# A change to a kernel

A Trainium2 kernel in raw Bass. Each change is traced through the code before it is run; then its result is given, and at the end why.

## The inputs

The reference program's inputs, by name, type and shape:

~~~text
L0_attn_x: float32 [4, 2048, 256]
L0_attn_qkv_w: float32 [256, 768]
L0_attn_qkv_b: float32 [768]
L0_attn_out_w: float32 [256, 256]
L0_attn_out_b: float32 [256]
L0_ffn_gate_w: float32 [16, 256]
L0_ffn_gate_bias: float32 [16]
L0_ffn_w1: float32 [16, 192, 256]
L0_ffn_w2: float32 [16, 256, 192]
L0_ffn_w3: float32 [16, 192, 256]
L0_ffn_ws1: float32 [192, 256]
L0_ffn_ws2: float32 [256, 192]
L0_ffn_ws3: float32 [192, 256]
L0_c: float32 [4, 256]
L0_wmod: float32 [256, 1536]
~~~

## The kernel

This version passes the check below. Parts that the changes do not touch are left out, as marked.

~~~python
from contextlib import ExitStack
import numpy as np
import concourse.bass as bass
from concourse import mybir
F32 = mybir.dt.float32
I32 = mybir.dt.int32
U32 = mybir.dt.uint32
BF16 = mybir.dt.bfloat16
ALU = mybir.AluOpType
ACT = mybir.ActivationFunctionType
AX = mybir.AxisListType
B, T, D, H, HD = 4, 2048, 256, 16, 16
N = B * T
NT = N // 128
E, I, G = 16, 192, 4
NE = E + 1
TOPK = 4
PARTS = 2
FIRST = (0, 32)
TILES = (32, 32)
MT = max(TILES)
NI = tuple(n * TOPK + E - 1 for n in TILES)
BIG = 1e30
EPS = 1e-5
class Queues:
    ENGINES = ("sync", "tensor", "vector", "scalar", "gpsimd")
    def __init__(self, nc, ctx):
        self.nc, self.ctx = nc, ctx
        self.q = {e: [] for e in self.ENGINES}
        self.sem, self.count = {}, {}
    def add(self, engine, fn, after=(), mark=None, dma=False):
        if mark is not None:
            if mark not in self.sem:
                self.sem[mark] = self.ctx.enter_context(self.nc.semaphore(mark))
                self.count[mark] = 0
            self.count[mark] += 16 if dma else 1
        flat = [x for t in after if t is not None for x in ([t] if isinstance(t[0], str) else t)]
        self.q[engine].append((fn, tuple(flat), mark, 16 if dma else 1))
        return None if mark is None else (mark, self.count[mark])
    def everything(self):
        return list(self.count.items())
    def pause(self, engine, tokens):
        self.q[engine].append((None, tuple(tokens), None, 0))
    def play(self, engine, eng):
        seen = {}
        for fn, after, mark, inc in self.q[engine]:
            for name, value in after:
                if seen.get(name, 0) < value:
                    eng.wait_ge(self.sem[name], value)
                    seen[name] = value
            if fn is None:
                continue
            ins = fn(eng)
            if mark is not None:
                ins.then_inc(self.sem[mark], inc)
class Arena:
    def __init__(self, nc, start):
        self.nc, self.at, self.n = nc, start, 0
    def __call__(self, name, shape, dt):
        size = int(np.prod(shape[1:])) * (2 if dt == BF16 else 4)
        size = (size + 31) // 32 * 32
        t = self.nc.alloc_sbuf_tensor_at(name, shape, dt, offset=self.at)
        self.at += size
        return t
def program(nc, x, wqk, wv, bqk, bv, wo, ob, gw, gbias, w13, w2, cT, wmod, ropec, ropes, consts, fconst, out):
    def scratch(name, shape, dt=F32):
        return nc.dram_tensor(name, shape, dt, kind="Internal").ap()
# ... lines 68 to 76 left out
    with ExitStack() as ctx:
        Q = Queues(nc, ctx)
        PB = ctx.enter_context(nc.psum_tensor("PB", [128, 8, 512], F32))
        A = Arena(nc, (int(nc.sbuf_base) + 31) // 32 * 32)
# ... lines 81 to 118 left out
        def load(dst, src, mark, after=()):
            return Q.add("sync", lambda e: e.dma_start(dst, src), after=after, mark=mark, dma=True)
# ... lines 121 to 126 left out
        def load_x(c):
            tx[c] = load(xt[:, c % 2], xch[c], f"l_x{c % 2}", [x_free[c % 2]])
# ... lines 129 to 191 left out
        now = {}
        def p_norm(c):
            s = c % 2
            for i in range(4):
                t = Q.add("vector", lambda e, i=i: e.bn_stats(st6[:, s, i, :], xt[:, s, i, :]), after=[tx[c]], mark="ln")
            for i in range(4):
                t = Q.add("vector", lambda e, i=i: e.bn_aggr(mv[:, s, i, :], st6[:, s, i, :]), after=[t], mark="ln")
            t = Q.add("vector", lambda e: e.tensor_scalar(ve[:, s, :], mv[:, s, :, 1], EPS, None, ALU.add), after=[t], mark="ln")
            now["rs", c] = Q.add("gpsimd", lambda e: e.tensor_tensor(rstd[:, s, :], ve[:, s, :], mhalf[:, :], ALU.pow),
                                 after=[t, t_k], mark="rs")
        def p_rows(c):
            s, b = c % 2, c // 4
            for i in range(4):
# ... lines 205 to 221 left out
        def p_qkv(c):
            s, b, tok = c % 2, c // 4, (c % 4) * 512
            th = now["hT", c]
            for z in (0, 1):
                tq = []
                for m in (2 * z, 2 * z + 1):
                    for f in (0, 1):
                        t = Q.add("tensor", lambda e, m=m, f=f: e.matmul(
                            PB[:, 2 + m, :], wqk_s[:, f, 128 * m:128 * m + 128], hT[:, s, f, :], start=f == 0, stop=f == 1),
                            after=[th, t_w, qk_free[m], t_gate], mark="qk")
                    tq.append(t)
                lo, hi = 2 + 2 * z, 3 + 2 * z
                C, S = rC[:, tok:tok + 512], rS[:, tok:tok + 512]
                def rot(dst, bank, tab):
                    return lambda e: e.scalar_tensor_tensor(out=dst, in0=PB[:, bank, :], scalar=bqk_s[:, bank - 2:bank - 1],
                                                            in1=tab, op0=ALU.add, op1=ALU.mult)
                for half, (tl, th_, op) in enumerate(((C, S, ALU.subtract), (S, C, ALU.add))):
                    Q.add("vector", rot(ta[:, half], lo, tl), after=[tq[0], ro[half]], mark="rot")
                    t = Q.add("vector", rot(tb[:, half], hi, th_), after=[tq[1]], mark="rot")
                    ro[half] = Q.add("gpsimd", lambda e, half=half, z=z, op=op: e.tensor_tensor(
                        r[:, s, 2 * z + half, :], ta[:, half], tb[:, half], op), after=[t, r_free[s]], mark="rsum")
                qk_free[2 * z] = qk_free[2 * z + 1] = t
# ... lines 244 to 259 left out
            now["r", c] = ro[1]
        def p_hi(c):
            s = c % 2
            t = Q.add("scalar", lambda e: e.activation(pt[:, s, 0], r[:, s], ACT.Copy), after=[now["r", c], pt_free[s]], mark="p_hi")
            r_free[s] = now["rest", c] = Q.add("gpsimd", lambda e: e.tensor_tensor(pe_[:, s], r[:, s], pt[:, s, 0], ALU.subtract),
                                               after=[t, pe_free[s]], mark="p_rest")
        def p_lo(c):
            s, b, tok = c % 2, c // 4, (c % 4) * 512
            t = Q.add("scalar", lambda e: e.activation(pt[:, s, 1], pe_[:, s], ACT.Copy), after=[now["rest", c]], mark="p_mid")
            t = pe_free[s] = Q.add("vector", lambda e: e.tensor_tensor(pt[:, s, 2], pe_[:, s], pt[:, s, 1], ALU.subtract),
                                   after=[t], mark="p_lo")
            for z in (0, 1):
                for k in range(3):
                    for half in (0, 1):
                        dst = parts_d[b, :, z, k, 8 * half:8 * half + 8, tok:tok + 512]
                        pt_free[s] = Q.add("sync", lambda e, k=k, z=z, half=half, dst=dst: e.dma_start(
                            dst, pt[:, s, k, 2 * z + half, :]), after=[t], mark=f"w_p{s}", dma=True)
        stages = (p_norm, p_rows, p_qkv, p_hi, p_lo)
        for it in range(16 + len(stages) - 1):
            for d in reversed(range(len(stages))):
                if 0 <= it - d < 16:
                    stages[d](it - d)
        done_p = Q.everything()
        A.at = phase_start
        L = A("L", [128, NT, 16], F32)
        sidu = A("sidu", [128, NT, 4], U32)
        wts = A("wts", [128, NT, 4], F32)
        tile_e = [A(f"tile_e{p}", [1, NI[p] + 1], I32) for p in range(PARTS)]
        gw_s = A("gw_s", [128, 2, 16], F32)
        gbB = A("gbB", [128, 16], F32)
        FC = MT + NI[0] + 1 + 1 + 2 * E
        fc_s = A("fc_s", [128, FC], F32)
        osb = A("osb", [128, 2, 512], F32)
        d16 = A("d16", [128, 2, 16], F32)
        r16 = A("r16", [128, 2, 16], F32)
        rden = A("rden", [128, 2, 512], F32)
        mx = A("mx", [128, 4, 16, 4], F32)
        nm = A("nm", [128, 4, 16], F32)
        nh = A("nh", [16, 2, 2, 128], BF16)
        XI = 5
# ... lines 300 to 302 left out
        lT = A("lT", [128, 2, 128], F32)
# ... lines 304 to 309 left out
        R = {n: A(n, [128, MT, 16], F32) for n in ("sg", "sb_", "rk", "cm", "sa")}
        R["selb"] = A("selb", [128, MT, 16], BF16)
        R["wsum"] = A("wsum", [128, MT], F32)
        R.update({n: A(n, [128, 16], F32) for n in ("cnt", "ntile", "zidx", "zpad")})
        R["cend"] = A("cend", [128, 2, 16], F32)
        R["zidu"] = A("zidu", [128, PARTS, 16], U32)
        R["utri"] = A("utri", [128, 128], BF16)
        R["onesb"] = A("onesb", [128, 128], BF16)
        on_at = A.at
        ON = A("ON", [128, 4, T], F32)
        qo_at = A.at
        QO = A("QO", [98, 3, 4, T], BF16)
        ko_at = A.at
        KO = A("KO", [98, 3, 4, T], BF16)
        v_at = A.at
        V = A("V", [128, 2, 16, 68], F32)
        NP = 5
        P = A("P", [128, NP, 2, 512], F32)
        for e in Q.ENGINES:
            Q.pause(e, done_p)
        t_mx = Q.add("vector", lambda e: e.memset(mx[:, :, :, :], -3.0e38), mark="a_mx")
        t_ones = Q.add("gpsimd", lambda e: e.memset(KO[96:98, :, :, :], 1.0), mark="a_ones")
        t_o0 = Q.add("vector", lambda e: e.memset(PB[:, 7, :], 0.0), mark="a_o0")
        Q.pause("vector", [t_mx, t_o0])
        def load_g(g, after):
            b, h0, s = g // 4, 4 * (g % 4), (g + 2) % 3
            for dst, z, plan in ((QO, 0, ((0, 0, 3), (48, 0, 2), (80, 0, 1))),
                                 (KO, 1, ((0, 0, 1), (16, 0, 1), (32, 0, 1), (48, 1, 1), (64, 1, 1), (80, 2, 1)))):
                for row, k, n in plan:
                    t = load(dst[row:row + 16 * n, s], parts_d[b, h0:h0 + 4, z, k:k + n].rearrange("h k d t -> (k d) h t"), f"l_g{s}", after)
            return t
        def load_v(g, after):
            return load(V[:, g % 2], v_d[g // 4, g % 4], f"l_v{g % 2}", after)
        units = [0]
        unit_read = []
        unit_banks = [4, 5, 6]
        bank7 = [None]
        def unit_bank():
            u = units[0]
            units[0] += 1
            if len(unit_banks) == 1:
                return 7, bank7[0] if bank7[0] is not None else unit_read[u - 1]
            n = len(unit_banks)
            return unit_banks[u % n], unit_read[u - n] if u >= n else None
        def unit_done(t):
            unit_read.append(t)
            if len(unit_banks) == 1:
                bank7[0] = None
        nm_dma = {}
        loaded = {}
        loaded_v = {}
        def max_units(g):
            s = (g + 2) % 3
            for j in range(4):
                for t in range(16):
                    n_all = 128 * (t + 1)
                    for kc in range((n_all + 511) // 512):
                        def emit(j=j, t=t, kc=kc, n=min(512, n_all - 512 * kc), last=512 * kc + 512 >= n_all):
                            bank, free = unit_bank()
                            tk = Q.add("tensor", lambda e: e.matmul(
                                PB[:, bank, 0:n], QO[0:96, s, j, 128 * t:128 * t + 128],
                                KO[0:96, s, j, 512 * kc:512 * kc + n], start=True, stop=True),
                                after=[loaded[g], free], mark="s")
                            if last:
                                tk = Q.add("tensor", lambda e: e.matmul(
                                    PB[:, bank, n - 128:n], identb[:, :], m1[:, :], start=False, stop=True,
                                    skip_group_check=True), mark="s")
                            unit_done(Q.add("vector", lambda e: e.tensor_reduce(
                                mx[:, j, t, kc:kc + 1], PB[:, bank, 0:n], AX.X, ALU.max), after=[tk], mark="mx"))
                        yield emit
                def fin(j=j):
                    now["nm"] = Q.add("vector", lambda e: e.tensor_reduce(nm[:, j, :], mx[:, j], AX.X, ALU.max, negate=True),
                                      after=[unit_read[-1]], mark="nm")
                yield fin
                def turn(j=j):
                    bank, free = unit_bank()
                    tk = Q.add("tensor", lambda e: e.transpose(PB[0:16, bank, 0:128], nm[:, j, :], ident[:, :]),
                               after=[now["nm"], free], mark="s")
                    tk = Q.add("vector", lambda e: e.tensor_copy(nh[:, j % 2, 0, :], PB[0:16, bank, 0:128]),
                               after=[tk, nm_dma.get((g, j - 2) if j > 1 else (g - 1, j + 2))], mark="nh")
                    tk = Q.add("vector", lambda e: e.tensor_tensor(nh[:, j % 2, 1, :], PB[0:16, bank, 0:128], nh[:, j % 2, 0, :],
                                                                   ALU.subtract), after=[tk], mark="mx")
                    unit_done(tk)
                    for k in (0, 1):
                        nm_dma[g, j] = Q.add("gpsimd", lambda e, k=k: e.dma_start(
                            QO[96 + k:97 + k, s, j, :].rearrange("o (t q) -> o t q", q=128),
                            nh[:, j % 2, k, :]), after=[tk, loaded[g]], mark=f"w_nm{j}", dma=True)
                yield turn
        on_tok = {}
        proj_tok = {}
        xin_free = [None] * XI
# ... lines 401 to 405 left out
        x1_tok, h2_tok, l_tok = {}, {}, {}
        t_rt = load(gw_s[:, :, :], gw.rearrange("(k p) n -> p k n", p=128), "l_rt")
        t_rt = load(fc_s[:, :], fconst, "l_rt")
        t_rt = load(gbB[:, :], gbias.partition_broadcast(128), "l_rt")
        def o_load(b, t):
            i = 16 * b + t
            if t == 0:
                now["ga", b] = load(gaB[:, :], mod_d[0, b].partition_broadcast(128), "l_ga", [gaB_free[0]])
                now["mod", b] = load(modB[:, :, :], mod_d[2:4, b].partition_broadcast(128), "l_mb", [modB_free[0]])
            now["xi", i] = load(xin[:, i % XI], x[128 * i:128 * i + 128, :], f"l_xi{i % XI}", [xin_free[i % XI]])
        def o_proj(b, t):
            i = 16 * b + t
            bank, free = unit_bank()
            for gi in range(4):
                tk = Q.add("tensor", lambda e, gi=gi: e.matmul(
                    PB[:, bank, 0:256], ON[:, gi, 128 * t:128 * t + 128], wo_s[:, gi, :], start=gi == 0, stop=gi == 3),
                    after=[free, on_tok[b, 3, t // 4]], mark="s")
            proj_tok[b, t] = tk
            now["xo", i] = Q.add("vector", lambda e: e.tensor_tensor(xo[:, i % 2], PB[:, bank, 0:256], obB[:, :], ALU.add),
                                 after=[tk, xo_free[i % 2]], mark="xo")
            unit_done(now["xo", i])
        def o_x1(b, t):
            i = 16 * b + t
            tk = Q.add("gpsimd", lambda e: e.tensor_tensor(xo[:, i % 2], xo[:, i % 2], gaB[:, :], ALU.mult),
                       after=[now["xo", i], now["ga", b]], mark="xg")
            gaB_free[0] = tk
            tk = Q.add("gpsimd", lambda e: e.tensor_tensor(xin[:, i % XI], xo[:, i % 2], xin[:, i % XI], ALU.add),
                       after=[tk, now["xi", i]], mark="x1")
            xo_free[i % 2] = now["x1", i] = tk
            x1_tok[i] = Q.add("sync", lambda e: e.dma_start(x1_d[128 * i:128 * i + 128, :], xin[:, i % XI]), after=[tk],
                              mark=f"w_x1{i % XI}", dma=True)
        def o_stat(b, t):
            i = 16 * b + t
            k = i % 2
            tk = Q.add("vector", lambda e: e.bn_stats(st6f[:, k], xin[:, i % XI]), after=[now["x1", i]], mark="ln2")
            tk = Q.add("vector", lambda e: e.bn_aggr(mvf[:, k], st6f[:, k]), after=[tk, now.get(("xn2", i - 2))], mark="ln2")
            tk = Q.add("vector", lambda e: e.tensor_scalar(vef[:, k:k + 1], mvf[:, k, 1:2], EPS, None, ALU.add), after=[tk, now.get(("rs2", i - 2))], mark="ln2")
            now["rs2", i] = Q.add("gpsimd", lambda e: e.tensor_tensor(rsf[:, k:k + 1], vef[:, k:k + 1], mhalf[:, 0:1], ALU.pow),
                                  after=[tk, now.get(("xn2", i - 2))], mark="rs2")
        def o_h2(b, t):
            i = 16 * b + t
            k, k3 = i % 2, i % 3
            tk = Q.add("vector", lambda e: e.tensor_scalar(
                h2t[:, k3], xin[:, i % XI], mvf[:, k, 0:1], rsf[:, k:k + 1], ALU.subtract, ALU.mult),
                after=[now["rs2", i], h2_free[k3]], mark="xn2")
            now["xn2", i] = tk
            xin_free[i % XI] = (tk, x1_tok[i])
            tk = Q.add("gpsimd", lambda e: e.tensor_tensor(h2t[:, k3], h2t[:, k3], modB[:, 1], ALU.mult), after=[tk, now["mod", b]], mark="md2")
            tk = Q.add("gpsimd", lambda e: e.tensor_tensor(h2t[:, k3], h2t[:, k3], modB[:, 0], ALU.add), after=[tk], mark="md2")
            modB_free[0] = now["h2", i] = tk
            h2_tok[i] = Q.add("sync", lambda e: e.dma_start(h2_d[128 * i:128 * i + 128, :], h2t[:, k3]), after=[tk],
                              mark=f"w_h2{k3}", dma=True)
        def o_turn(b, t):
            i = 16 * b + t
            bank, free = unit_bank()
            for f in (0, 1):
                tk = Q.add("tensor", lambda e, f=f: e.transpose(
                    PB[:, bank, 128 * f:128 * f + 128], h2t[:, i % 3, 128 * f:128 * f + 128], ident[:, :]),
                    after=[now["h2", i], free], mark="s")
            h2_free[i % 3] = (tk, h2_tok[i])
            now["lT", i] = Q.add("scalar", lambda e: e.activation(
                lT[:, :, :], PB[:, bank, 0:256].rearrange("p (f q) -> p f q", f=2), ACT.Copy), after=[tk, lT_free[0]], mark="lT")
            unit_done(now["lT", i])
        def o_logits(b, t):
            i = 16 * b + t
            bank, free = unit_bank()
            for f in (0, 1):
                tk = Q.add("tensor", lambda e, f=f: e.matmul(PB[:, bank, 0:16], lT[:, f, :], gw_s[:, f, :],
                                                             start=f == 0, stop=f == 1), after=[now["lT", i], t_rt, free], mark="s")
            lT_free[0] = tk
            l_tok[i] = Q.add("vector", lambda e: e.tensor_copy(L[:, i, :], PB[:, bank, 0:16]), after=[tk], mark="L")
            unit_done(l_tok[i])
        o_stages = (o_load, o_proj, o_x1, o_stat, o_h2, o_turn, o_logits)
        def project(b):
            for it in range(16 + len(o_stages) - 1):
                for d in reversed(range(len(o_stages))):
                    if 0 <= it - d < 16 and o_stages[d] is not None:
                        o_stages[d](b, it - d)
                        yield
        st_read = [None, None]
        p_read = [None] * NP
        np_ = [0]
        o_free = [t_o0]
        osb_free = [None, None]
        d16_free = [None, None]
        r16_free = [None, None]
        rd_free = [None, None]
        nchunk = [0]
        done_g = {}
        pend = []
        late = []
        def tick(n=1):
            for _ in range(n):
                for x_ in list(late):
                    x_[0] -= 1
                    if x_[0] <= 0:
                        late.remove(x_)
                        x_[1]()
        def st_one(g, p, c, kt, jj, pb):
            s, j = (g + 2) % 3, 2 * p + jj
            q0 = max(c * 512, kt * 128)
            n = (c + 1) * 512 - q0
            diag = kt >= 4 * c
# ... lines 509 to 515 left out
            if diag:
                te = Q.add("gpsimd", lambda e: e.affine_select(
                    out=P[:, pb, :, 0:128], in_=P[:, pb, :, 0:128], compare_op=ALU.is_ge, fill=0.0, base=0,
                    pattern=[[0, 2], [1, 128]], channel_multiplier=-1), after=[te], mark="cut")
            return pb, te, q0 - c * 512, n
        def pv(g, c, kt, pair):
# ... lines 522 to 524 left out
            for j in range(4):
                pb, te, o0, n = pair[j // 2]
                tk = Q.add("tensor", lambda e, j=j, pb=pb, o0=o0, n=n: e.matmul(
                    PB[32 * j:32 * j + 17, 7, o0:512], V[:, g % 2, kt, 17 * j:17 * j + 17], P[:, pb, j % 2, 0:n],
                    start=kt == 0, stop=True, skip_group_check=True),
                    after=[pair[0][1], pair[1][1], loaded_v[g], o_free[0] if kt == 0 else None], mark="pv")
            for pb, *_ in pair:
                p_read[pb] = tk
# ... lines 533 to 538 left out
            def invert():
                t2 = d16_free[ob_] = Q.add("vector", lambda e: e.reciprocal(r16[:, ob_, :], d16[:, ob_, :]),
                                           after=[t1, r16_free[ob_]], mark="rd")
                t3 = r16_free[ob_] = Q.add("sync", lambda e: e.dma_start(
                    rd_d[ch].rearrange("j (a f) -> (j a) f", f=16), r16[:, ob_, :]), after=[t2], mark=f"w_rd{ob_}", dma=True)
                for j in range(4):
                    t4 = load(rden[32 * j:32 * j + 32, ob_, :], rd_d[ch, j].partition_broadcast(32), f"l_rd{ob_}", [t3, rd_free[ob_]])
                now["rd", ch] = t4
            def norm():
                need = [proj_tok[b - 1, 4 * c + i] for i in range(4)] if b > 0 else []
                ton = Q.add("gpsimd", lambda e: e.tensor_tensor(
                    ON[:, gi, 512 * c:512 * c + 512], osb[:, ob_], rden[:, ob_], ALU.mult), after=[now["rd", ch], toc, *need], mark="on")
                osb_free[ob_] = rd_free[ob_] = ton
                on_tok[b, gi, c] = ton
            late.append([4, invert])
            late.append([8, norm])
            return tk
        def group(g, pump):
            mu = list(max_units(g + 1)) if g < 15 else []
            done = [0]
            def unit(limit):
                if done[0] < min(limit, len(mu)):
                    mu[done[0]]()
                    done[0] += 1
            for i, (c, kt) in enumerate([(c, kt) for c in range(4) for kt in range(4 * c + 4)]):
                want = min(len(mu), -(-len(mu) * (i + 1) // 38))
                pbs = [(np_[0] + k) % NP for k in (0, 1)]
                np_[0] += 2
                st_one(g, 0, c, kt, 0, pbs[0])
                unit(want)
                p0 = st_one(g, 0, c, kt, 1, pbs[0])
                unit(want)
                if len(pend) == 2:
                    g_, *rest = pend.pop(0)
                    done_g[g_] = pv(g_, *rest)
                unit(want)
                st_one(g, 1, c, kt, 0, pbs[1])
                unit(want)
                p1 = st_one(g, 1, c, kt, 1, pbs[1])
                while done[0] < want:
                    unit(want)
                pend.append((g, c, kt, (p0, p1)))
                if i >= 2:
                    for x_ in pump:
                        x_[1] += x_[2]
                        while x_[1] >= 1:
                            x_[1] -= 1
                            next(x_[0], None)
                tick()
                if i == 9 and 0 < g and g + 2 < 16:
                    loaded[g + 2] = load_g(g + 2, [done_g[g - 1]])
                if i == 9 and g < 15:
                    loaded_v[g + 1] = load_v(g + 1, [done_g[g - 1]] if g > 0 else [])
                if g == 15 and 9 <= i < 9 + 3 * len(w_parts) and i % 3 == 0:
                    load_w13(w_parts[(i - 9) // 3])
        for g in range(3):
# ... lines 595 to 600 left out
        def load_w13(part):
            lo, hi = part
            for f in (0, 1):
                t_ew["w13"] = load(W13[f][:, lo:hi], w13[f, :, lo:hi], "l_ew", [done_g[14]])
# ... lines 605 to 608 left out
        hs_free = [None] * 3
        flat = {n: R[n][:, :, :].rearrange("p t e -> p (t e)") for n in ("sg", "rk", "sa")}
        hs = [flat["sg"][:, 0:256], flat["sg"][:, 256:512], flat["rk"][:, 0:256]]
        zr = flat["sa"][:, 0:256]
        hs_n = [0]
        def route(p):
            T0, PT = FIRST[p], TILES[p]
            sg, sb_, rk, cm, sa, selb = (R[n][:, 0:PT, :] for n in ("sg", "sb_", "rk", "cm", "sa", "selb"))
            gs, gt, gr, slot = sa[:, :, 0:4], sa[:, :, 4:8], sa[:, :, 8:12], sg
            wsum = R["wsum"][:, 0:PT]
            cnt, ntile, zidx, zpad = (R[n][:, :] for n in ("cnt", "ntile", "zidx", "zpad"))
            cend = R["cend"]
            n_i = NI[p] + 1
            tie, tic = (cm.rearrange("p t e -> p (t e)")[0:1, n_i * k:n_i * k + n_i] for k in (0, 1))
            k128, tix = fc_s[:, 0:PT], fc_s[0:1, MT:MT + n_i]
            o = MT + NI[0] + 1
            iotas, spare = fc_s[:, o:o + 1], fc_s[:, o + 1 + E * p:o + 1 + E * p + E]
            if p == 0:
                t_on = Q.add("gpsimd", lambda e: e.memset(R["onesb"][:, :], 1.0), mark="f_o")
                ready["ut"] = Q.add("gpsimd", lambda e: e.affine_select(
                    out=R["utri"][:, :], in_=R["onesb"][:, :], compare_op=ALU.is_gt, fill=0.0, base=0, pattern=[[1, 128]],
                    channel_multiplier=-1), after=[t_on], mark="f_u")
            last = [(l_tok[T0 + PT - 1], *([*ready["slots", p - 1], ready["z", p - 1], t_tail[p - 1]] if p else []))]
            def vec(fn, *more):
                last[0] = Q.add("vector", fn, after=[last[0], *more], mark="rt")
            last[0] = Q.add("scalar", lambda e: e.activation(sg, L[:, T0:T0 + PT, :], ACT.Exp, scale=-1.0),
                            after=[last[0]], mark="sge")
            vec(lambda e: e.tensor_scalar(rk, sg, 1.0, None, ALU.add))
            vec(lambda e: e.reciprocal(sg, rk))
            yield
            vec(lambda e: e.tensor_tensor(sb_, sg, gbB[:, :].unsqueeze(1).broadcast_to([128, PT, 16]), ALU.add), t_rt)
            m4 = sb_.rearrange("p t (g m) -> p t g m", m=4)
            first = True
            for a in range(4):
                for c in range(a + 1, 4):
                    vec(lambda e, a=a, c=c, d=gs if first else gt: e.tensor_tensor(d, m4[:, :, :, a], m4[:, :, :, c], ALU.add))
                    if not first:
                        vec(lambda e: e.tensor_tensor(gs, gs, gt, ALU.max))
                    first = False
                    yield
            vec(lambda e: e.memset(gr, 0.0))
            vec(lambda e: e.memset(rk, 0.0))
            def ranks(vals, rank, tmp, n):
                for d in range(1, n):
                    lo, hi = vals[:, :, 0:n - d], vals[:, :, d:n]
                    vec(lambda e, lo=lo, hi=hi, d=d: e.tensor_tensor(tmp[:, :, 0:n - d], lo, hi, ALU.is_ge))
                    vec(lambda e, d=d: e.tensor_tensor(rank[:, :, d:n], rank[:, :, d:n], tmp[:, :, 0:n - d], ALU.add))
                    vec(lambda e, d=d: e.scalar_tensor_tensor(
                        out=rank[:, :, 0:n - d], in0=rank[:, :, 0:n - d], scalar=1.0, in1=tmp[:, :, 0:n - d],
                        op0=ALU.add, op1=ALU.subtract))
                    yield
            yield from ranks(gs, gr, gt, 4)
            vec(lambda e: e.tensor_scalar(gr, gr, 2.0, None, ALU.is_lt))
            vec(lambda e: e.tensor_scalar(gt, gr, -1.0, BIG, ALU.add, ALU.mult))
            vec(lambda e: e.tensor_tensor(m4, m4, gr.unsqueeze(3).broadcast_to([128, PT, 4, 4]), ALU.mult))
            vec(lambda e: e.tensor_tensor(m4, m4, gt.unsqueeze(3).broadcast_to([128, PT, 4, 4]), ALU.add))
            yield
            yield from ranks(sb_, rk, cm, 16)
            vec(lambda e: e.tensor_scalar(selb, rk, 4.0, None, ALU.is_lt))
            t_sel = last[0]
            vec(lambda e: e.tensor_tensor(cm, selb, sg, ALU.mult))
            vec(lambda e: e.tensor_reduce(wsum, cm, AX.X, ALU.add))
            vec(lambda e: e.tensor_scalar(wsum, wsum, 1e-20, None, ALU.add))
            vec(lambda e: e.reciprocal(wsum, wsum))
            vec(lambda e: e.tensor_tensor(cm, cm, wsum.unsqueeze(2).broadcast_to([128, PT, 16]), ALU.mult))
            vec(lambda e: e.tensor_scalar(cm, cm, 2.5, None, ALU.mult))
            yield
            for lo in range(0, PT, 32):
                n = min(32, PT - lo)
                for mat, dst in ((R["onesb"], sa), (R["utri"], slot)):
                    bank, free = unit_bank()
                    tk = Q.add("tensor", lambda e, lo=lo, n=n, mat=mat, bank=bank: e.matmul(
                        PB[:, bank, 0:16 * n], mat[:, :], selb[:, lo:lo + n, :].rearrange("p t e -> p (t e)"), start=True, stop=True),
                        after=[t_sel, ready["ut"], free], mark="s")
                    vec(lambda e, lo=lo, n=n, dst=dst, bank=bank: e.tensor_copy(
                        dst[:, lo:lo + n, :], PB[:, bank, 0:16 * n].rearrange("p (t e) -> p t e", e=16)), tk)
                    unit_done(last[0])
                    yield
            vec(lambda e: e.tensor_tensor(slot, slot, sa, ALU.subtract))
            bufs = [sa, sb_]
            d = 1
            while d < PT:
                a_, b_ = bufs
                vec(lambda e, a_=a_, b_=b_, d=d: e.tensor_copy(b_[:, 0:d, :], a_[:, 0:d, :]))
                vec(lambda e, a_=a_, b_=b_, d=d: e.tensor_tensor(b_[:, d:PT, :], a_[:, d:PT, :], a_[:, 0:PT - d, :], ALU.add))
                bufs = [b_, a_]
                d *= 2
                yield
            inc, other = bufs
            vec(lambda e: e.tensor_tensor(slot, slot, inc, ALU.add))
            vec(lambda e: e.tensor_copy(cnt, inc[:, PT - 1, :]))
            ticmp = other.rearrange("p t e -> p (t e)").rearrange("p (e t) -> p e t", e=16)
            vec(lambda e: e.tensor_tensor(ticmp, cnt.unsqueeze(2).broadcast_to([128, 16, PT]),
                                          k128.unsqueeze(1).broadcast_to([128, 16, PT]), ALU.is_gt), t_rt)
            vec(lambda e: e.tensor_reduce(ntile, ticmp, AX.X, ALU.add))
            yield
            vec(lambda e: e.tensor_copy(cend[:, 0, :], ntile))
            cur, d = 0, 1
            while d < 16:
                vec(lambda e, cur=cur, d=d: e.tensor_copy(cend[:, 1 - cur, 0:d], cend[:, cur, 0:d]))
                vec(lambda e, cur=cur, d=d: e.tensor_tensor(cend[:, 1 - cur, d:16], cend[:, cur, d:16], cend[:, cur, 0:16 - d], ALU.add))
                cur, d = 1 - cur, 2 * d
            ce_, base = cend[:, cur, :], cend[:, 1 - cur, :]
            vec(lambda e: e.tensor_tensor(base, ce_, ntile, ALU.subtract))
            vec(lambda e: e.tensor_scalar(base, base, 128.0, None, ALU.mult))
            yield
            vec(lambda e: e.tensor_tensor(slot, slot, base.unsqueeze(1).broadcast_to([128, PT, 16]), ALU.add))
            vec(lambda e: e.tensor_tensor(zidx, base, cnt, ALU.add))
            vec(lambda e: e.scalar_tensor_tensor(out=zidx, in0=zidx, scalar=iotas, in1=spare, op0=ALU.add, op1=ALU.subtract))
            vec(lambda e: e.scalar_tensor_tensor(out=zpad, in0=ntile, scalar=128.0, in1=cnt, op0=ALU.mult, op1=ALU.subtract))
            vec(lambda e: e.tensor_scalar(zpad, zpad, iotas, None, ALU.is_gt))
            vec(lambda e: e.tensor_tensor(zidx, zidx, zpad, ALU.mult))
            vec(lambda e: e.tensor_tensor(R["zidu"][:, p, :], zidx, spare, ALU.add))
            ready["zi", p] = last[0]
            yield
            sidx = other.rearrange("p t e -> p (t e)")[:, 0:4 * PT].rearrange("p (t j) -> p t j", j=4)
            for j in range(TOPK):
                for src, dst in ((slot, sidx[:, :, j]), (cm, wts[:, T0:T0 + PT, j])):
                    vec(lambda e, src=src, j=j: e.scalar_tensor_tensor(
                        out=inc, in0=rk, scalar=float(j), in1=src, op0=ALU.is_equal, op1=ALU.mult))
                    vec(lambda e, dst=dst: e.tensor_reduce(dst, inc, AX.X, ALU.add))
                yield
            vec(lambda e: e.tensor_copy(sidu[:, T0:T0 + PT, :], sidx))
            ready["idx", p] = last[0]
            vec(lambda e: e.memset(tie, 0.0))
            for z in range(E):
                vec(lambda e, z=z: e.tensor_scalar(tic, tix, ce_[0:1, z:z + 1], None, ALU.is_ge))
                vec(lambda e: e.tensor_tensor(tie, tie, tic, ALU.add))
                if z % 3 == 2:
                    yield
            vec(lambda e: e.tensor_copy(tile_e[p][:, :], tie))
            ready["rt", p] = last[0]
            yield
        def scatter(p):
            ends = {}
            rows = {}
            t_z = Q.add("gpsimd", lambda e: e.memset(zr, 0.0), after=[ready["rt", p]], mark="f_z")
            for z in range(TILES[p] * TOPK, NI[p] + 1):
                t_tail[p] = Q.add("sync", lambda e, z=z: e.dma_start(xg_d[p][128 * z:128 * z + 128, :], zr),
                                  after=[t_z], mark=f"w_t{p}", dma=True)
            yield
            def fetch(t_):
                i, k = FIRST[p] + t_, (hs_n[0] + t_) % 3
                rows[t_] = load(hs[k], h2_d[128 * i:128 * i + 128, :], f"l_hs{k}", [h2_tok[i], hs_free[k], ready["rt", p]])
            fetch(0)
            fetch(1)
            for z in range(E):
                ready["z", p] = Q.add("gpsimd", lambda e, z=z: e.indirect_dma_start(
                    xg_d[p][:, :], bass.IndirectOffsetOnAxis(R["zidu"][:, p, z:z + 1], 0), zr, None),
                    after=[ready["zi", p], t_tail[p], t_z], mark=f"w_z{p}", dma=True)
                yield
            for t_ in range(TILES[p]):
                i, k = FIRST[p] + t_, (hs_n[0] + t_) % 3
                for j in range(TOPK):
                    ends[k] = hs_free[k] = Q.add("gpsimd", lambda e, i=i, j=j, k=k: e.indirect_dma_start(
                        xg_d[p][:, :], bass.IndirectOffsetOnAxis(sidu[:, i, j:j + 1], 0), hs[k], None),
                        after=[ready["idx", p], ready["z", p], rows[t_]], mark=f"w_s{p}{k}", dma=True)
                    yield
                if t_ + 2 < TILES[p]:
                    fetch(t_ + 2)
            hs_n[0] += TILES[p]
            ready["slots", p] = tuple(ends.values())
        def chain(*gens):
            for f in gens:
                yield from f
        def drain(f):
            for _ in f:
                pass
        part0 = chain(route(0), scatter(0))
        for g in range(16):
            pump = []
            if g % 4 == 0 and g > 0:
                pump.append([project(g // 4 - 1), 0.0, 6])
            if 9 <= g <= 14 and g != 12:
                pump.append([part0, 0.0, 0.6 if g < 11 else 1.6])
            group(g, pump)
            if g % 4 == 0 and g > 0:
                drain(pump[0][0])
        drain(part0)
        for x_ in pend:
            t_end = pv(*x_)
            tick()
        while late:
            tick()
        A.at = qo_at + NE * 2 * I * 4
        W2 = [A("W20", [128, NE, 256], F32)]
        GB = A("GB", [128, 4, 256], F32)
        assert A.at <= ko_at
        A.at = ko_at + NE * 2 * I * 4
        W2.append(A("W21", [128, NE, 256], F32))
        xT = A("xT", [128, 2, 2, 128], F32)
        yo = A("yo", [128, 2, 256], F32)
# ... lines 801 to 806 left out
        XS = 6
# ... lines 808 to 823 left out
        ha_free = [None] * 2
        ht_free = [tuple(unit_read[-3:])] * 2
        haT_free = [t_end] * 2
        y_free = [tuple(unit_read[-3:])]
        yo_free = [None] * 2
        xs_free = [t_end] * XS
        written = {}
        regs = {}
        def job_load(n, job):
            kind, p, i = job
            src, after = (xg_d[p], [ready["slots", p]]) if kind == "x" else (h2_d, [h2_tok[i]])
            if kind == "s":
                now["xs", i] = load(xs[:, n % XS], x1_d[128 * i:128 * i + 128, :], f"l_x1{n % XS}", [x1_tok[i], xs_free[n % XS]])
            return load(xq[:, n % 3], src[128 * i:128 * i + 128, :], f"l_q{n % 3}", [*after, xq_free[n % 3]])
        def job_in(n, job, tl):
            k = n % 2
            for f in (0, 1):
                t = Q.add("tensor", lambda e, f=f: e.transpose(PB[:, k, 128 * f:128 * f + 128], xq[:, n % 3, 128 * f:128 * f + 128], ident[:, :]),
                          after=[tl, xT_psum[k]], mark="jt")
            xq_free[n % 3] = t
            t = Q.add("scalar", lambda e: e.activation(xT[:, k], PB[:, k, 0:256].rearrange("p (f q) -> p f q", f=2), ACT.Copy),
                      after=[t, xT_free[k]], mark="xT")
            xT_psum[k] = t
            return t
        RB = 8
        def expert_of(job, eng):
            kind, p, i = job
            if kind != "x":
                return None
            if (p, i) not in regs:
                n = min(RB, NI[p] + 1 - i)
                half = i // RB % 2 * RB
                eng.load(pe_regs[half:half + n], tile_e[p][0:1, i:i + n])
                for j in range(n):
                    regs[p, i + j] = eng.snap(pe_regs[half + j], min_val=0, max_val=E)
            return regs[p, i]
# ... lines 860 to 865 left out
                def mm(e, f=f):
                    ex = expert_of(job, e)
                    w = W13[f][:, E, :] if ex is None else W13[f][:, bass.ds(ex, 1), :]
                    return e.matmul(PB[:, 2 + k, 0:2 * I], xT[:, k, f, :], w, start=f == 0, stop=f == 1)
# ... lines 870 to 876 left out
        def job_turn(n, job, th):
            k = n % 2
            Q.add("tensor", lambda e: e.transpose(PB[:, 4 + k, 0:128], ha[:, k, 0:128], ident[:, :]), after=[th, ht_free[k]], mark="ht")
            t = Q.add("tensor", lambda e: e.transpose(PB[0:64, 4 + k, 128:256], ha[:, k, 128:192], ident[:, :]), mark="ht")
            ha_free[k] = t
            Q.add("scalar", lambda e: e.activation(haT[:, k, 0, :], PB[:, 4 + k, 0:128], ACT.Copy), after=[t, haT_free[k]], mark="haT")
            t = Q.add("scalar", lambda e: e.activation(haT[0:64, k, 1, :], PB[0:64, 4 + k, 128:256], ACT.Copy), mark="haT")
            ht_free[k] = t
            return t
# ... lines 886 to 888 left out
            def mm(e, half):
                ex = expert_of(job, e)
                rows = slice(0, 128) if half == 0 else slice(0, 64)
                w = W2[half][rows, E, :] if ex is None else W2[half][rows, bass.ds(ex, 1), :]
                return e.matmul(PB[:, 6, 0:256], haT[rows, k, half, :], w, start=half == 0, stop=half == 1)
# ... lines 894 to 912 left out
        yg_free = [t_end] * 2
        def collect(p):
            wy = [written["y", p, k] for k in (0, 1)]
            if p == 0:
                wy += [proj_tok[3, t_] for t_ in range(16)]
            rows = {}
            def fetch(t_):
                i, k = FIRST[p] + t_, t_ % 2
                for j in range(TOPK):
                    rows[t_] = Q.add("gpsimd", lambda e, j=j: e.indirect_dma_start(
                        yg[:, k, j, :], None, y_d[p][:, :], bass.IndirectOffsetOnAxis(sidu[:, i, j:j + 1], 0)),
                        after=[*wy, ready["idx", p], yg_free[k]], mark=f"l_yg{k}", dma=True)
            fetch(0)
            for t_ in range(TILES[p]):
                i, k = FIRST[p] + t_, t_ % 2
                if t_ + 1 < TILES[p]:
                    fetch(t_ + 1)
                yield
                used = None
                if p > 0:
                    while ("used", t_) not in now:
                        yield
                    used = now["used", t_]
                t = Q.add("vector", lambda e, t_=t_, i=i, k=k: e.tensor_scalar(
                    acc[:, t_, :], yg[:, k, 0, :], wts[:, i, 0:1], None, ALU.mult), after=[rows[t_], used, ready["idx", p]], mark="cb")
                for j in range(1, TOPK):
                    t = Q.add("vector", lambda e, t_=t_, i=i, k=k, j=j: e.scalar_tensor_tensor(
                        out=acc[:, t_, :], in0=yg[:, k, j, :], scalar=wts[:, i, j:j + 1], in1=acc[:, t_, :], op0=ALU.mult, op1=ALU.add),
                        after=[t], mark="cb")
                yg_free[k] = now["acc", i] = t
        lag = []
        count = [0]
        def run(jobs, *pumps):
            pumps = [[f, 0.0, rate] for f, rate in pumps]
            n0 = count[0]
            rows = {}
            def ahead(m):
                if m < len(jobs):
                    rows[m] = job_load(n0 + m, jobs[m])
            ahead(0)
            ahead(1)
            for m, job in enumerate([*jobs, None, None, None]):
                if job is not None:
                    n = count[0]
                    count[0] += 1
                    lag.append([n, job, 0, None, rows.get(m)])
                for x_ in list(lag):
                    n, jb, st_, tk, tl = x_
                    if st_ == 0:
                        x_[3] = job_in(n, jb, tl)
                        ahead(m + 2)
                    elif st_ == 1:
                        x_[3] = job_gate(n, jb, tk)
                    elif st_ == 2:
                        x_[3] = job_turn(n, jb, tk)
                    else:
                        job_down(n, jb, tk, tl)
                        lag.remove(x_)
                    x_[2] += 1
                for f in pumps:
                    f[1] += f[2]
                    while f[1] >= 1:
                        f[1] -= 1
                        next(f[0], None)
            for f in pumps:
                drain(f[0])
        routed = [[("x", p, i) for i in range(NI[p])] for p in range(PARTS)]
        run(routed[0], (chain(project(3), route(1), scatter(1)), 3))
        run(routed[1], (collect(0), 0.25))
        run([("s", p, FIRST[p] + i) for p in range(PARTS) for i in range(TILES[p])], (collect(1), 0.6))
        Q.pause("sync", [(k, v) for k, v in Q.everything() if k.startswith("w_")])
        block = ctx.enter_context(nc.Block())
        @block.sync
        def _(eng):
            Q.play("sync", eng)
        @block.tensor
        def _(eng):
            pe_regs.extend(eng.alloc_register(f"expert{j}") for j in range(2 * RB))
            Q.play("tensor", eng)
        @block.vector
        def _(eng):
            Q.play("vector", eng)
        @block.scalar
        def _(eng):
            Q.play("scalar", eng)
        @block.gpsimd
        def _(eng):
            Q.play("gpsimd", eng)
def tables():
    inv = (1.0 / (np.float32(10000.0) ** (np.arange(0, HD, 2, dtype=np.float32) / np.float32(HD)))).astype(np.float32)
# ... lines 1003 to 1013 left out
    fcon[:, MT + n] = k
    for p in range(PARTS):
        fcon[:, MT + 1 + n + E * p:MT + 1 + n + E * p + E] = (NI[p] + 1 + np.arange(E)[None, :]) * 128 + k[:, None]
    return np.ascontiguousarray(np.tile(c, (16, 1))), np.ascontiguousarray(np.tile(s, (16, 1))), cons, fcon
def kernel(L0_attn_x, L0_attn_qkv_w, L0_attn_qkv_b, L0_attn_out_w, L0_attn_out_b, L0_ffn_gate_w, L0_ffn_gate_bias,
# ... lines 1019 to 1052 left out
    args = {n: nc.dram_tensor(f"in_{n}", v.shape, mybir.dt.from_np(v.dtype), kind="ExternalInput").ap()
            for n, v in arrays.items()}
    args["out"] = nc.dram_tensor("out_0", (N, D), F32, kind="ExternalOutput").ap()
# ... lines 1056 to 1059 left out
~~~

## The check

Each version is built for the chip and then run in the instruction-level simulator with its race detector on. The run must end, and the outputs must be finite and agree with the reference within bounds. A version can fail by a data race, a semaphore race, a deadlock, NaN or inf, wrong values, a read of memory that it has not written, or a refusal by the build. The simulator fills memory that was never written with NaN and refuses most reads of bytes that still belong to an earlier tile.

## Change 1, to the kernel above

~~~diff
--- before.py
+++ after.py
@@ -274,11 +274,11 @@
                         dst = parts_d[b, :, z, k, 8 * half:8 * half + 8, tok:tok + 512]
                         pt_free[s] = Q.add("sync", lambda e, k=k, z=z, half=half, dst=dst: e.dma_start(
                             dst, pt[:, s, k, 2 * z + half, :]), after=[t], mark=f"w_p{s}", dma=True)
-        stages = (p_norm, p_rows, p_qkv, p_hi, p_lo)
-        for it in range(16 + len(stages) - 1):
-            for d in reversed(range(len(stages))):
+        stages = ((p_rows, 1), (p_qkv, 2), (p_lo, 4), (p_hi, 3), (p_norm, 0))
+        for it in range(16 + 4):
+            for stage, d in stages:
                 if 0 <= it - d < 16:
-                    stages[d](it - d)
+                    stage(it - d)
         done_p = Q.everything()
         A.at = phase_start
         L = A("L", [128, NT, 16], F32)
@@ -374,12 +374,13 @@
                                 tk = Q.add("tensor", lambda e: e.matmul(
                                     PB[:, bank, n - 128:n], identb[:, :], m1[:, :], start=False, stop=True,
                                     skip_group_check=True), mark="s")
-                            unit_done(Q.add("vector", lambda e: e.tensor_reduce(
-                                mx[:, j, t, kc:kc + 1], PB[:, bank, 0:n], AX.X, ALU.max), after=[tk], mark="mx"))
+                            now["mx"] = Q.add("vector", lambda e: e.tensor_reduce(
+                                mx[:, j, t, kc:kc + 1], PB[:, bank, 0:n], AX.X, ALU.max), after=[tk], mark="mx")
+                            unit_done(now["mx"])
                         yield emit
                 def fin(j=j):
                     now["nm"] = Q.add("vector", lambda e: e.tensor_reduce(nm[:, j, :], mx[:, j], AX.X, ALU.max, negate=True),
-                                      after=[unit_read[-1]], mark="nm")
+                                      after=[now["mx"]], mark="nm")
                 yield fin
                 def turn(j=j):
                     bank, free = unit_bank()
@@ -479,7 +480,9 @@
         def project(b):
             for it in range(16 + len(o_stages) - 1):
                 for d in reversed(range(len(o_stages))):
-                    if 0 <= it - d < 16 and o_stages[d] is not None:
+                    if 0 <= it - d < 16:
+                        while o_stages[d] is o_proj and (b, 3, (it - d) // 4) not in on_tok:
+                            yield
                         o_stages[d](b, it - d)
                         yield
         st_read = [None, None]
@@ -631,28 +634,30 @@
             last = [(l_tok[T0 + PT - 1], *([*ready["slots", p - 1], ready["z", p - 1], t_tail[p - 1]] if p else []))]
             def vec(fn, *more):
                 last[0] = Q.add("vector", fn, after=[last[0], *more], mark="rt")
+            def any_(fn, *more):
+                last[0] = Q.add("gpsimd" if p == 0 else "vector", fn, after=[last[0], *more], mark="rg" if p == 0 else "rt")
             last[0] = Q.add("scalar", lambda e: e.activation(sg, L[:, T0:T0 + PT, :], ACT.Exp, scale=-1.0),
                             after=[last[0]], mark="sge")
             vec(lambda e: e.tensor_scalar(rk, sg, 1.0, None, ALU.add))
             vec(lambda e: e.reciprocal(sg, rk))
             yield
-            vec(lambda e: e.tensor_tensor(sb_, sg, gbB[:, :].unsqueeze(1).broadcast_to([128, PT, 16]), ALU.add), t_rt)
+            any_(lambda e: e.tensor_tensor(sb_, sg, gbB[:, :].unsqueeze(1).broadcast_to([128, PT, 16]), ALU.add), t_rt)
             m4 = sb_.rearrange("p t (g m) -> p t g m", m=4)
             first = True
             for a in range(4):
                 for c in range(a + 1, 4):
-                    vec(lambda e, a=a, c=c, d=gs if first else gt: e.tensor_tensor(d, m4[:, :, :, a], m4[:, :, :, c], ALU.add))
+                    any_(lambda e, a=a, c=c, d=gs if first else gt: e.tensor_tensor(d, m4[:, :, :, a], m4[:, :, :, c], ALU.add))
                     if not first:
                         vec(lambda e: e.tensor_tensor(gs, gs, gt, ALU.max))
                     first = False
                     yield
-            vec(lambda e: e.memset(gr, 0.0))
-            vec(lambda e: e.memset(rk, 0.0))
+            any_(lambda e: e.memset(gr, 0.0))
+            any_(lambda e: e.memset(rk, 0.0))
             def ranks(vals, rank, tmp, n):
                 for d in range(1, n):
                     lo, hi = vals[:, :, 0:n - d], vals[:, :, d:n]
                     vec(lambda e, lo=lo, hi=hi, d=d: e.tensor_tensor(tmp[:, :, 0:n - d], lo, hi, ALU.is_ge))
-                    vec(lambda e, d=d: e.tensor_tensor(rank[:, :, d:n], rank[:, :, d:n], tmp[:, :, 0:n - d], ALU.add))
+                    any_(lambda e, d=d: e.tensor_tensor(rank[:, :, d:n], rank[:, :, d:n], tmp[:, :, 0:n - d], ALU.add))
                     vec(lambda e, d=d: e.scalar_tensor_tensor(
                         out=rank[:, :, 0:n - d], in0=rank[:, :, 0:n - d], scalar=1.0, in1=tmp[:, :, 0:n - d],
                         op0=ALU.add, op1=ALU.subtract))
@@ -660,8 +665,8 @@
             yield from ranks(gs, gr, gt, 4)
             vec(lambda e: e.tensor_scalar(gr, gr, 2.0, None, ALU.is_lt))
             vec(lambda e: e.tensor_scalar(gt, gr, -1.0, BIG, ALU.add, ALU.mult))
-            vec(lambda e: e.tensor_tensor(m4, m4, gr.unsqueeze(3).broadcast_to([128, PT, 4, 4]), ALU.mult))
-            vec(lambda e: e.tensor_tensor(m4, m4, gt.unsqueeze(3).broadcast_to([128, PT, 4, 4]), ALU.add))
+            any_(lambda e: e.tensor_tensor(m4, m4, gr.unsqueeze(3).broadcast_to([128, PT, 4, 4]), ALU.mult))
+            any_(lambda e: e.tensor_tensor(m4, m4, gt.unsqueeze(3).broadcast_to([128, PT, 4, 4]), ALU.add))
             yield
             yield from ranks(sb_, rk, cm, 16)
             vec(lambda e: e.tensor_scalar(selb, rk, 4.0, None, ALU.is_lt))
@@ -670,7 +675,7 @@
             vec(lambda e: e.tensor_reduce(wsum, cm, AX.X, ALU.add))
             vec(lambda e: e.tensor_scalar(wsum, wsum, 1e-20, None, ALU.add))
             vec(lambda e: e.reciprocal(wsum, wsum))
-            vec(lambda e: e.tensor_tensor(cm, cm, wsum.unsqueeze(2).broadcast_to([128, PT, 16]), ALU.mult))
+            any_(lambda e: e.tensor_tensor(cm, cm, wsum.unsqueeze(2).broadcast_to([128, PT, 16]), ALU.mult))
             vec(lambda e: e.tensor_scalar(cm, cm, 2.5, None, ALU.mult))
             yield
             for lo in range(0, PT, 32):
@@ -684,18 +689,18 @@
                         dst[:, lo:lo + n, :], PB[:, bank, 0:16 * n].rearrange("p (t e) -> p t e", e=16)), tk)
                     unit_done(last[0])
                     yield
-            vec(lambda e: e.tensor_tensor(slot, slot, sa, ALU.subtract))
+            any_(lambda e: e.tensor_tensor(slot, slot, sa, ALU.subtract))
             bufs = [sa, sb_]
             d = 1
             while d < PT:
                 a_, b_ = bufs
                 vec(lambda e, a_=a_, b_=b_, d=d: e.tensor_copy(b_[:, 0:d, :], a_[:, 0:d, :]))
-                vec(lambda e, a_=a_, b_=b_, d=d: e.tensor_tensor(b_[:, d:PT, :], a_[:, d:PT, :], a_[:, 0:PT - d, :], ALU.add))
+                any_(lambda e, a_=a_, b_=b_, d=d: e.tensor_tensor(b_[:, d:PT, :], a_[:, d:PT, :], a_[:, 0:PT - d, :], ALU.add))
                 bufs = [b_, a_]
                 d *= 2
                 yield
             inc, other = bufs
-            vec(lambda e: e.tensor_tensor(slot, slot, inc, ALU.add))
+            any_(lambda e: e.tensor_tensor(slot, slot, inc, ALU.add))
             vec(lambda e: e.tensor_copy(cnt, inc[:, PT - 1, :]))
             ticmp = other.rearrange("p t e -> p (t e)").rearrange("p (e t) -> p e t", e=16)
             vec(lambda e: e.tensor_tensor(ticmp, cnt.unsqueeze(2).broadcast_to([128, 16, PT]),
@@ -730,7 +735,7 @@
                 yield
             vec(lambda e: e.tensor_copy(sidu[:, T0:T0 + PT, :], sidx))
             ready["idx", p] = last[0]
-            vec(lambda e: e.memset(tie, 0.0))
+            any_(lambda e: e.memset(tie, 0.0))
             for z in range(E):
                 vec(lambda e, z=z: e.tensor_scalar(tic, tix, ce_[0:1, z:z + 1], None, ALU.is_ge))
                 vec(lambda e: e.tensor_tensor(tie, tie, tic, ALU.add))
@@ -775,12 +780,15 @@
             for _ in f:
                 pass
         part0 = chain(route(0), scatter(0))
+        proj = [project(b) for b in range(4)]
         for g in range(16):
             pump = []
             if g % 4 == 0 and g > 0:
-                pump.append([project(g // 4 - 1), 0.0, 6])
-            if 9 <= g <= 14 and g != 12:
-                pump.append([part0, 0.0, 0.6 if g < 11 else 1.6])
+                pump.append([proj[g // 4 - 1], 0.0, 4])
+            if g % 4 == 3:
+                pump.append([proj[g // 4], -8.0, 2])
+            if 9 <= g <= 14:
+                pump.append([part0, 0.0, 0.6 if g < 11 else 1.2])
             group(g, pump)
             if g % 4 == 0 and g > 0:
                 drain(pump[0][0])
@@ -977,9 +985,9 @@
             for f in pumps:
                 drain(f[0])
         routed = [[("x", p, i) for i in range(NI[p])] for p in range(PARTS)]
-        run(routed[0], (chain(project(3), route(1), scatter(1)), 3))
+        run(routed[0], (chain(proj[3], route(1), scatter(1)), 3))
         run(routed[1], (collect(0), 0.25))
-        run([("s", p, FIRST[p] + i) for p in range(PARTS) for i in range(TILES[p])], (collect(1), 0.6))
+        run([("s", p, FIRST[p] + i) for p in range(PARTS) for i in range(TILES[p])], (collect(1), 0.5))
         Q.pause("sync", [(k, v) for k, v in Q.everything() if k.startswith("w_")])
         block = ctx.enter_context(nc.Block())
         @block.sync
~~~

### Trace

1. The hunks in order.
 - Phase-1 stage order becomes rows, qkv, lo, hi, norm with delays 1, 2, 4, 3, 0. It touches `hT`, `r`, `pt`, `pe_`, `mv`, `rstd` and the slot tokens.
 - The `mx` reduce token is kept in `now["mx"]`, and `fin` waits on it.
 - `project` stalls on a missing `on_tok` and loses its None test.
 - `route` gains `any_`: gpsimd with semaphore `rg` for p == 0, else vector with `rt`.
 - Many `vec` calls become `any_`, on `sb_`, `gs`, `gt`, `gr`, `rk`, `m4`, `cm`, `slot`, `tie`.
 - `proj` generators are created once. They are pumped at g%4==3 (start -8, rate 2) and at g%4==0 (rate 4). `part0` also runs in g=12, at rate 1.2.
 - The tail uses `proj[3]`, and the `collect(1)` rate falls from 0.6 to 0.5.

2. Phase 1: does the new order pick up a stale free token? At it=6 the calls are p_rows(5), p_qkv(4), p_lo(2), p_hi(3), p_norm(6). p_qkv(4) writes `r[:, 0]` after `r_free[0]`, which was set by p_hi(2) at it=5. p_hi(3) writes `pt[:, 1]` after `pt_free[1]` and `pe_[:, 1]` after `pe_free[1]`, both from p_lo(1) at it=5. p_lo(2) reads `now["rest", 2]`, made at it=5. At it=2, p_rows(1) then p_qkv(0) reads `now["hT", 0]` from it=1. At it=19 only p_lo(15) runs, using rest from it=18. Every producer sits in an earlier iteration, so the order within one iteration does not change a slot's token.

3. p_norm(6) needs `tx[6]` and overwrites `mv[:, 0]`, last used by p_rows(4) at it=5. p_norm stays last in the iteration. The inside of p_rows and part of p_qkv are left out. Their visible buffers are double-slotted or guarded by `qk_free` and `ro`, which are tokens taken at add time.

4. Could a queue cycle arise? `Queues.add` returns counts already reached by earlier adds, and every `after` refers to such a token. Each wait therefore points backwards in one global order, and no cycle is possible from reordering calls. What remains possible is a Python KeyError or a generator that yields for ever.

5. The `fin` hunk. `nm[:, j]` reads all of `mx[:, j]`, written by vector reduces with mark `mx`. The latest `mx` count includes the earlier ones, since ScalarE, VectorE and GpSimd queues are strict FIFO by the Trainium skill's "PSUM — Partial Sum Buffer". The old `unit_read[-1]` could be a projection's `lT` token; the new one names the real producer. For the overwrite of `nm[:, j]` against last round's transpose, the vector's `nh` copy waited on that transpose's `s` count before. Closed.

6. Projection pacing: do `proj_tok` keys exist when `norm` asks? In group 3, chunk 0 ends at i=3, its pv is popped at i=5, and `norm` fires at the tick of i=12. Chunk 1 has its pv at i=13 and norm at 20; chunk 2 at 25 and 32; chunk 3 at i=1 and i=8 of group 4.
 The pump counts from i=2: -6, -4, -2, 0, then 2 at i=6, so two calls per trip. o_load(0) runs, then o_proj(0) stalls until i=13. Eighteen calls carry it to o_proj(4) about i=22, and 28 more to o_proj(8) about i=36. The group ends near t=9.

7. Group 4 gives four calls per trip from i=2. t=10 and 11 come by about i=5, t=12 stalls until i=9, and t=15 lands before i=25. `need` for group 4 chunk 0 at i=12 wants t=0..3; chunk 1 at i=20 wants 4..7; chunk 2 at i=32 wants 8..11; chunk 3 fires in group 5, after the drain. All keys exist. The drain at the end of group 4 cannot spin, because `on_tok[0, 3, 3]` has existed since i=8.

8. Does an early o_proj read `ON` too soon? It waits on `on_tok[b, 3, t // 4]`, the gpsimd `on` count, which also includes gi=0..2 of that chunk. Concurrent norms write other column ranges. Two projections never overlap: proj[0] drains in g=4 and proj[1] starts in g=7, so `gaB`, `modB`, `xin`, `h2t` and `lT` keep their single sequence of frees.

9. proj[3] in g=15. Units use banks 4, 5, 6 while `mu` is empty. Each `unit_bank` is paired with `unit_done` before a yield, so `unit_read[u - n]` stays aligned. `ht_free` and `y_free` take `unit_read[-3:]` after the loop, now covering proj[3]'s last three units, one per bank. W13 parts overlay `QO`/`KO`: 17*384*4 = 26112 bytes, below slot 2 at 32768, which g=15 reads. proj[3] touches neither. The last chunk's `on_tok[3, 3, 3]` comes from the pend and late flush, before the tail `run` drains proj[3]. `collect(0)` then finds all `proj_tok[3, t_]`. The lines that switch to bank 7 are left out; the printed branch waits on `bank7[0]` or the previous unit.

10. `part0` in g=12. route(0) starts at g=9 and takes `l_tok[31]`, from proj[1] drained in g=8. It reads `L` rows 0..31 while proj[2] writes rows 32..47 in g=11 and 12. Scatter uses `hs` over `sg` and `rk`, which no projection names. The rest is drained after the loop.

11. `any_` ordering. Each `vec` or `any_` op waits on `last[0]`, whichever engine made it, and sets `last[0]`; these ops of route form one serial chain. The page "GPSIMD Engine Reference" in the Trainium skill warns that consecutive Pool instructions are no barrier between cores. Here `memset(gr)` and `memset(rk)` are chained by an `rg` wait, and every op works in its own partitions anyway. `rg` is raised by gpsimd alone and `rt` by vector alone, so no wait can be met by mixed increments.

12. Moved operands: `sb_`, `sg`, `gbB`, `rank`, `tmp`, `cm`, `wsum`, `slot`, `sa`, `inc` are all SBUF fp32. The PSUM readers (`tensor_copy` from `PB`) stay `vec`, so the rule that GpSimd cannot reach PSUM holds. Ops moved are add, mult, subtract and memset. The first `any_` reads `gbB` and carries `t_rt`; `k128` still carries `t_rt` on vector. `ready["zi"]`, `ready["idx"]`, `ready["rt"]` and `t_sel` follow `vec` ops whose chain includes the gpsimd ones. `memset(tie)` is followed by vector adds waiting on it.

13. The `collect(1)` rate: can job_down for p=1 outrun `now["acc", i]`? Job_down is partly unseen; suppose it needs the key. The job for t runs down at m=35+t, before the pump, when floor(0.5*m) calls have been made. The k-th call makes acc of k-2. t=0: 17 calls, 2 needed. t=30: m=65, 32 calls, 32 needed. t=31: m=66, 33 calls, 33 needed. It just fits, provided no call stalled.

14. Stalls: call k lands at m=2k-1 and wants `("used", k-2)`. If job_down sets it, that happens at m=k+1. For k=2 both are m=3, and the job precedes the pump; later k have room. No call is wasted, so the exact fit stands. 0.5 accumulates without rounding.

15. Weighing: order inside phase 1 is neutral, pacing keys exist, and the gpsimd split is a full chain. The riskiest new access is the last `acc` tile at m=66, closed by the count of step 13, with the early `ON` read closed by `after=[free, on_tok[b, 3, t // 4]]`. What could still go wrong lies in unseen parts of p_rows and job_down. The forecast is a pass.

Verdict before the run: it passes the check (chance of passing: 86 in 100).

### Result

The version passed the check.

## Why change 1 passed

A near version failed with a data race:

~~~text
RaceCondition: Single-core race (core 0)
READ(mx_98) without proper synchronization with prior op WRITE(mx_98) which is DVE instruction #1292, but this READ is only synchronized with DVE instructions through #1291.
Prior Instruction I-30490 : DVE TensorReduce wait:S[s]>=1112 out=[dt.float32@mx_98_set+190:[[256, 128], [1, 1]]] in=[dt.float32@PB_set+2048:[[4096, 128], [1, 512]]] op=AluOpType.max axis=AxisListType.X  update:S[mx]++1
Current Instruction I-30497 : DVE TensorReduce wait:S[lT]>=3 out=[dt.float32@nm_99_set+32:[[64, 128], [1, 16]]] in=[dt.float32@mx_98_set+128:[[256, 128], [4, 16], [1, 4]]] op=AluOpType.max axis=AxisListType.X negate=True  update:S[nm]++1
~~~

From that version to this one:

~~~diff
--- before.py
+++ after.py
@@ -375,10 +375,11 @@
                                     PB[:, bank, n - 128:n], identb[:, :], m1[:, :], start=False, stop=True,
                                     skip_group_check=True), mark="s")
-                            unit_done(Q.add("vector", lambda e: e.tensor_reduce(
-                                mx[:, j, t, kc:kc + 1], PB[:, bank, 0:n], AX.X, ALU.max), after=[tk], mark="mx"))
+                            now["mx"] = Q.add("vector", lambda e: e.tensor_reduce(
+                                mx[:, j, t, kc:kc + 1], PB[:, bank, 0:n], AX.X, ALU.max), after=[tk], mark="mx")
+                            unit_done(now["mx"])
                         yield emit
                 def fin(j=j):
                     now["nm"] = Q.add("vector", lambda e: e.tensor_reduce(nm[:, j, :], mx[:, j], AX.X, ALU.max, negate=True),
-                                      after=[unit_read[-1]], mark="nm")
+                                      after=[now["mx"]], mark="nm")
                 yield fin
                 def turn(j=j):
~~~

The change pumps `project` inside group 3 and at new rates, so a projection unit can fall just before `fin`, where the wait could most easily break. `after=[now["mx"]]` names the last `mx` reduce, whatever unit came between.

The near version waited on `unit_read[-1]`. In g=3 each j yields 40 reduces, then `fin` and `turn`, 168 entries in all. At i=27 `want` is 124, so all reduces for j=2 are issued. That trip's two projection calls, the 29th and 30th from i=13, are `o_turn` of t=2 and one more stage. `o_turn` stores the third `lT` token, and `fin` opens i=28. This matches `wait:S[lT]>=3`, `nm_99_set+32` (j=2) and `mx_98_set+190` (j=2, t=15, kc=2).

The opening kernel held by alignment. With 6 calls a trip, the only `fin` that followed live projection calls directly opened i=9, after the 42 calls of i=2 to i=8. The last unit there was `o_proj`, whose `xo` token is a later vector instruction.

The rule comes from the message: a read needs proper synchronization with the write, by a wait that covers it or an explicit drain, even on one engine. The Trainium skill's VectorE page says that AWS's compiler likewise treats a same-engine read-after-write as needing a semaphore.

On a chip. No chip run of this version is shown, and a pass in the simulator leaves that open.

The trace in hindsight. The forecast was right. Step 5 decided it: the old token "could be a projection's `lT` token", exactly the near version's wait.

Step 9 is false in "now covering proj[3]'s last three units". When `ht_free` is built, proj[3] has issued `o_proj` only up to about t=9, and the tail `run` issues the rest. The slice covers the last three units so far. Its "one per bank" also rests on the left-out bank switch.

Step 15 calls the last `acc` tile the riskiest access, but the run of the near version points at `fin`. The counts of steps 6, 7, 13 and 14 recount correctly. Steps 13 and 14 guess at what `job_down` needs and sets; the pass settles that doubt for the simulator, and likewise the unseen parts of `p_rows`.

To carry over. When a change interleaves a second generator that shares a "last unit" list, check every wait taken from the end of that list: where it guards a read, it must cover the producer of the bytes read, whichever unit was issued last.
